# A change to a kernel

A Trainium2 kernel in raw Bass. Each change is traced through the code before it is run; then its result is given, and at the end why.

## The inputs

From the reference program:

~~~python
kernel_name = 'mk_seq_postln_d4_jaxref_r8_6eb67b'
~~~

The reference program's inputs, by name, type and shape:

~~~text
L0_attn_x: float32 [16, 256, 128]
L0_attn_Wq: float32 [128, 128]
L0_attn_bq: float32 [128]
L0_attn_Wk: float32 [128, 128]
L0_attn_bk: float32 [128]
L0_attn_Wv: float32 [128, 128]
L0_attn_bv: float32 [128]
L0_attn_Wo: float32 [128, 128]
L0_attn_bo: float32 [128]
L0_ffn_router_w: float32 [128, 8]
L0_ffn_w1: float32 [8, 128, 512]
L0_ffn_b1: float32 [8, 512]
L0_ffn_w2: float32 [8, 512, 128]
L0_ffn_b2: float32 [8, 128]
L1_attn_W: float32 [384, 128]
L1_attn_b: float32 [384]
L1_ffn_W_r: float32 [128, 128]
L1_ffn_W_k: float32 [128, 128]
L1_ffn_W_v: float32 [128, 128]
L1_ffn_mu_r: float32 [128]
L1_ffn_mu_k: float32 [128]
L2_attn_Wq: float32 [128, 128]
L2_attn_Wk: float32 [128, 128]
L2_attn_Wv: float32 [128, 128]
L2_attn_Wo: float32 [128, 128]
L2_ffn_W_r: float32 [128, 128]
L2_ffn_W_k: float32 [128, 128]
L2_ffn_W_v: float32 [128, 128]
L2_ffn_mu_r: float32 [128]
L2_ffn_mu_k: float32 [128]
L3_attn_W_q: float32 [128, 64]
L3_attn_W_k: float32 [128, 64]
L3_attn_W_v: float32 [128, 64]
L3_attn_W_o: float32 [64, 128]
L3_ffn_gate_w: float32 [16, 128]
L3_ffn_w1: float32 [16, 128, 512]
L3_ffn_w2: float32 [16, 512, 128]
~~~

## The kernel

This version passes the check below. Parts that the changes do not touch are left out, as marked.

~~~python
from contextlib import ExitStack
import numpy as np
import concourse.bass as bass
from concourse import mybir
P = 128
D = 128
SEQS = 16
S = 256
TILES = SEQS * S // P
HEADS = 16
DH = D // HEADS
SLOTS = 4
EPS = 1e-5
E0 = 8
F = 512
FC = F // P
CAP0 = SEQS * S
ROOM0 = CAP0 + S
GROUPS0 = 2 * SEQS + E0 - 1
# ... lines 20 to 25 stand in the diff
U32 = mybir.dt.uint32
ALU = mybir.AluOpType
ACT = mybir.ActivationFunctionType
AX = mybir.AxisListType
# ... lines 30 to 33 left out
class Seq:
    def __init__(self, n, slot, least, turn):
        self.n, self.slot, self.least, self.turn = n, slot, least, turn
    def back(self, k):
        return self.n - (k if isinstance(self.n, int) else min(k, self.least))
def sweep(eng, lags, step, n=SEQS, lead=0):
    def peeled(s):
        step(lambda k: Seq(s - k, (s - k) % SLOTS, s - k, (s - k) // SLOTS) if 0 <= s - k < n else None)
    first = lags - 1 + lead
    full = n - first
    for s in range(first):
        peeled(s)
    with eng.Fori(0, full // SLOTS) as i:
        for c in range(SLOTS):
            s0 = first + c
            step(lambda k: Seq(SLOTS * i + (s0 - k), (s0 - k) % SLOTS, s0 - k,
                               i + (s0 - k) // SLOTS))
    for s in range(first + full // SLOTS * SLOTS, n + lags - 1):
        peeled(s)
# ... lines 53 to 56 left out
        self.res, self.res_sb = slots("res", [P, 2, D]), sem("res_sb" + name)
# ... lines 58 to 64 left out
def wait(eng, sem, n):
    if isinstance(n, int) and n <= 0:
        return
    eng.wait_ge(sem, n)
def wait_apart(eng, sem, n, passed):
    wait(eng, sem, n)
    eng.sem_inc(passed, 1)
def post_norm_stack(nc, x, mats, cols, rows, router0, pack0,
                    w_l3, wo_l3, gate, pack3, out):
    with ExitStack() as ctx:
        def sb(name, shape, dt=F32, at=ctx):
            return at.enter_context(nc.sbuf_tensor(name, shape, dt))
        def sem(name):
            return ctx.enter_context(nc.semaphore(name))
        xg = sb("xg", [P, TILES, D])
# ... lines 80 to 83 left out
        ident = sb("ident", [P, P])
        ident16 = sb("ident16", [P, P], BF16)
        ones = sb("ones", [P, P])
        upto = sb("upto", [P, 2, P])
        hide_k = sb("hide_k", [P, P], BF16)
# ... lines 89 to 101 stand in the diff
        LD = 64
        rw0 = sb("rw0", [P, E0])
        rw3 = sb("rw3", [P, E3])
        wl = sb("wl", [P, 3, LD])
        wo = sb("wo", [P, D])
        iota_e = sb("iota_e", [P, EM])
        iota_g = sb("iota_g", [P, NG])
        base0 = sb("base0", [P, 2, E0])
        base3 = sb("base3", [P, 2, E3])
# ... lines 111 to 117 stand in the diff
        lg = [sb(f"lg{i}", [P, 2, EM]) for i in range(2)]
        top = [sb(f"top{i}", [P, 2, 8]) for i in range(2)]
        topi = [sb(f"topi{i}", [P, 2, 8], U32) for i in range(2)]
# ... lines 121 to 125 left out
        pick = [sb(f"pick{i}", [P, 2, 2, EM]) for i in range(2)]
        pl = [sb(f"pl{i}", [P, 4, 2]) for i in range(2)]
# ... lines 128 to 134 stand in the diff
        run = [sb(f"run{i}", [P, EM]) for i in range(2)]
        with ExitStack() as mem:
# ... lines 137 to 153 left out
        p0 = psum("p0", [P, 512])
# ... lines 155 to 158 left out
        passed = sem("passed")
        consts = sem("consts")
# ... lines 161 to 166 left out
        x_loaded = [sem(f"x_loaded{i}") for i in range(SLOTS)]
        xt_ps = sem("xt_ps")
# ... lines 169 to 198 left out
        CONSTS = 11
        cleared = sem("cleared")
        xr_loaded = [sem(f"xr_loaded{i}") for i in range(SLOTS)]
# ... lines 202 to 210 left out
        def load_x(sp, q, done, normed):
            if normed == "mixed":
                wait_apart(sp, mixed.ln_x, 2 * (q.n + 1), passed)
            else:
                if normed:
                    wait_apart(sp, ln_x, 2 * (normed - SEQS + q.n + 1), passed)
                else:
                    sp.wait_ge(x_first, 16)
# ... lines 219 to 229 stand in the diff
        def norm_stats(dve, q, done, of=None):
            of = of or every
            dve.wait_ge(of.res_sb, done + q.n + 1)
            for t in range(2):
                nc.vector.bn_stats(of.st[q.slot][:, t, :], of.res[q.slot][:, t, :]).then_inc(of.ln_st, 1)
            for t in range(2):
                wait_apart(dve, of.ln_st, 2 * (done + q.n) + 1 + t, passed)
                nc.vector.bn_aggr(of.mv[q.slot][:, t, :], of.st[q.slot][:, t, :]).then_inc(of.ln_mv, 1)
        def norm_rstd(pool, q, done, of=None):
            of = of or every
            wait_apart(pool, of.ln_mv, 2 * (done + q.n + 1), passed)
            nc.gpsimd.tensor_scalar(of.ve[q.slot][:, :, :], of.mv[q.slot][:, :, 1:2], EPS, None,
                                    ALU.add).then_inc(of.ln_ve, 1)
            pool.wait_ge(of.ln_ve, done + q.n + 1)
            nc.gpsimd.tensor_tensor(of.rstd[q.slot][:, :, :], of.ve[q.slot][:, :, :],
                                    half[:, :].unsqueeze(2), ALU.pow).then_inc(of.ln_rs, 1)
# ... lines 246 to 255 left out
        def heads_sync(sp, a, g, n, routed):
            def step(at):
# ... lines 258 to 264 left out
                if (q := at(1)):
# ... lines 266 to 268 left out
                    wait_apart(sp, to_scr, 16 * (a + q.n + 1), passed)
                    wait_apart(sp, ts_ps, 16 * (a + q.back(3)), passed)
                    sp.wait_ge(stack_zero, SLOTS * (2 if a == 0 else 3))
                    for first, n_rows in ((0, 24), (24, 16), (40, 8)):
                        src = scr[q.slot, 0:n_rows // DH, 0].rearrange("t (d h) k -> t d (h k)", h=HEADS)
                        sp.dma_start(qs[q.slot][first:first + n_rows, :, :].rearrange("r h k -> r (h k)"), src).then_inc(stacked[q.slot], 16)
                        src = scr[q.slot, 3 - n_rows // DH, 1].rearrange("(d h) k -> d (h k)", h=HEADS)
                        sp.dma_start(ks[q.slot][first:first + n_rows, :, :].rearrange("r h k -> r (h k)"),
                                     src.unsqueeze(0).to_broadcast([n_rows // DH, DH, HEADS * S])
                                     ).then_inc(stacked[q.slot], 16)
# ... lines 279 to 285 stand in the diff
                b, kt = j // 2, j % 2
                pe.wait_ge(stacked[q.slot], SPLITS * (a // SLOTS + q.turn + 1))
                pe.wait_ge(mrows[q.slot], 32 * (a // SLOTS + q.turn + 1))
# ... lines 289 to 335 left out
            def between(at, j, u):
# ... lines 337 to 371 left out
                if routed and (j, u) == (3, 0) and (q := at(5)):
# ... lines 373 to 376 left out
                    if at(4):
# ... lines 378 to 386 stand in the diff
                        if at(5):
                            pe.wait_ge(xrt_sb, at(5).n + 1)
                        ranks_tensor(pe, q, 0, E0, p0[:, S:S + 2 * E0])
                    if (q := at(5)):
# ... lines 391 to 394 left out
                        if at(4):
                            pe.wait_ge(res_sb, n_of(layer) + at(4).n + 1)
# ... lines 397 to 424 left out
            def step(at):
                for j in range(8):
                    for u in range(2):
                        if (q := at(2) if j >= T0 else at(3)):
                            scores_t(q, (j - T0) % 8, u)
                        if (q := at(1) if j >= M0 else at(2)):
                            scores_m(q, (j - M0) % 8, u)
                        between(at, j, u)
                    if (q := at(2) if j >= V0 else at(3)):
                        times_v(q, (j - V0) % 8)
# ... lines 435 to 579 left out
        def heads_pool(pool, a, n, layer, routed):
# ... lines 581 to 585 left out
            def step(at):
                if (q := at(4)):
# ... lines 588 to 594 stand in the diff
                    nc.gpsimd.tensor_tensor(rem[s][:, :, :], qk[s][:, :, :], parts[s][:, 0, :, :],
# ... lines 596 to 599 left out
                if layer == 0 and (q := at(3)):
# ... lines 601 to 603 left out
                    wait(pool, res_sb, q.back(3))
                    for t in range(2):
                        ins = nc.gpsimd.tensor_tensor(xb[q.slot][:, t:t + 1, :], xg[:, bass.ds(2 * q.n + t, 1), :],
# ... lines 607 to 613 stand in the diff
            kq = [sb(f"kq{i}", [P, 2, S], F32, mem) for i in range(2)]
# ... lines 615 to 660 left out
            def step(at):
                if (q := at(0)):
                    copy_xt(act, q, g)
                at = behind(at, 1)
                if (q := at(1)):
                    s = q.slot % 2
                    act.wait_ge(s1_nb, 2 * q.n + 2)
                    wait(act, y1_ps, q.back(1))
                    for t in range(2):
                        nc.scalar.activation(e1[s][:, t, :], (pt1, pm1)[s][:, t * S:t * S + S], ACT.Exp,
                                             bias=nb1[s][:, t:t + 1], scale=1.0 / D,
                                             accum_out=sum1[s][:, t:t + 1]).then_inc(e1_sb, 1)
                if (q := at(0)):
                    act.wait_ge(kq_ps, q.n + 1)
                    wait(act, s1_ps, q.back(1))
                    for i, b in enumerate(("bq1", "bk1")):
                        nc.scalar.activation(kq[q.slot % 2][:, i, :], p1[:, i * S:i * S + S], ACT.Identity,
                                             bias=col(b)).then_inc(kq_sb, 1)
            sweep(act, 6, step)
        def single_vector(dve, n):
# ... lines 681 to 749 left out
            def step(at):
                if (q := at(0)):
                    copy_xt(act, q, g)
                    act.wait_ge(xt_sb, g + q.n + 1)
                    wait(act, mix_sb, 2 * (a + q.back(1)))
                    for c in range(2):
                        nc.scalar.mul(before[q.slot % 2][:, c, :], xt[q.slot][:, 0:S],
                                      omu[:, 2 * layer - 2 + c:2 * layer - 1 + c]).then_inc(before_sb, 1)
                at = behind(at, 1)
                if (q := at(1)):
                    act.wait_ge(r_ps, a + q.n + 1)
                    nc.scalar.activation(rs[q.slot][:, :, :], p1[:, 0:S].rearrange("p (t d) -> p t d", t=2),
                                         ACT.Sigmoid).then_inc(r_sb, 1)
                    act.wait_ge(k_ps, a + q.n + 1)
                    wait(act, ka_sb, a + q.back(1))
                    nc.scalar.activation(kr[q.slot % 2][:, :], pt0[:, 0:S], ACT.Relu).then_inc(kr_sb, 1)
# ... lines 766 to 790 left out
            def step(at):
                at = behind(at, 1)
                if (q := at(1)):
                    s = q.slot % 2
                    pool.wait_ge(kr_sb, a + q.n + 1)
                    wait(pool, vf_ps, a + q.back(1))
                    nc.gpsimd.tensor_tensor(ka[s][:, :], kr[s][:, :], kr[s][:, :], ALU.mult).then_inc(ka_sb, 1)
                if (q := at(2)):
                    norm_rstd(pool, q, n)
            sweep(pool, 5, step)
        def norm_pool(pool, n, lags, lag):
            def step(at):
                if (q := at(lag)):
                    norm_rstd(pool, q, n)
# ... lines 805 to 901 left out
        def linear_vector(dve, n):
            def step(at):
# ... lines 904 to 941 left out
                if (q := at(2)):
# ... lines 943 to 947 left out
                    last.then_inc(res_sb, 1)
                    norm_stats(dve, q, n)
            sweep(dve, 5, step)
        def load_x_routed(sp, g, n, before, each):
            def step(at):
                if (q := at(0)):
                    wait_apart(sp, scattered[q.slot], before // SLOTS + each * q.turn, passed)
                    load_x(sp, q, g, n)
            sweep(sp, 3, step)
        def load_x_only(sp, lags, g, n):
            def step(at):
# ... lines 959 to 968 stand in the diff
        oh_sb, sel_sb, rank_ps, rank_sb, pick_sb, pl_sb = (sem(s) for s in (
# ... lines 970 to 972 left out
        zeroed = sem("zeroed")
        scattered = [sem(f"scattered{i}") for i in range(SLOTS)]
        def route_tensor(pe, a, g, E, rw):
            def step(at):
                if (q := at(0)):
                    wait(pe, xt_sb, g + q.n)
                    transpose_x(pe, q, g)
                if (q := at(1)):
                    ranks_tensor(pe, q, a, E, pt0)
                if (q := at(0)):
                    pe.wait_ge(xt_sb, g + q.n + 1)
                    wait(pe, lg_sb, a + q.n)
                    for t in range(2):
                        last = pe.matmul(p1[:, t * E:t * E + E], xt[q.slot][:, 1 + t * P:1 + t * P + P], rw[:, :],
                                         start=True, stop=True)
                    last.then_inc(lg_ps, 1)
            sweep(pe, 3, step)
        def route_scalar(act, a, g, E):
            def step(at):
                if (q := at(0)):
                    copy_xt(act, q, g)
                if (q := at(1)):
                    exp_gaps(act, q, a, E)
# ... lines 996 to 1030 left out
        def put(dve, q, a, E, choices, base, bank, part):
# ... lines 1032 to 1036 left out
            of_seq = bass.ds(2 * q.n, 2)
# ... lines 1038 to 1046 left out
            elif choices == 2:
                e2 = sm[s][:, 0, :]
                if part == 2:
# ... lines 1050 to 1052 left out
                    nc.vector.tensor_tensor(gs[s][:, :, 0:E], eg[s][:, :, 0:E], oh[s][:, 1, :, 0:E],
                                            ALU.mult).then_inc(wt_sb, 1)
                elif part == 3:
                    dve.wait_ge(rank_sb, k + 1)
                    for i in range(2):
                        nc.vector.tensor_tensor(pick[s][:, i, :, 0:E], oh[s][:, i, :, 0:E], rank[s][:, :, 0:E],
                                                ALU.mult).then_inc(pick_sb, 1)
                    dve.wait_ge(wt_sb, w0 + 1)
                    nc.vector.tensor_reduce(e2, gs[s][:, :, 0:E], AX.X, ALU.add).then_inc(wt_sb, 1)
                elif part == 4:
                    dve.wait_ge(pick_sb, 2 * (k + 1))
                    nc.vector.tensor_reduce(both, pick[s][:, :, :, 0:E], AX.X, ALU.add).then_inc(pl_sb, 1)
                    dve.wait_ge(wt_sb, w0 + 2)
                    nc.vector.tensor_scalar(sm[s][:, 1, :], e2, 1.0, None, ALU.add).then_inc(wt_sb, 1)
                elif part == 5:
# ... lines 1068 to 1075 stand in the diff
                    dve.wait_ge(wt_sb, w0 + 4)
                    nc.vector.tensor_tensor(weight[:, of_seq, 1:2], e2.unsqueeze(2), weight[:, of_seq, 0:1],
                                            ALU.mult).then_inc(wt_sb, 1)
            else:
                keep, lost, all_e, inv_e = (sm[s][:, i, :] for i in range(4))
                if part == 2:
                    dve.wait_ge(rank_ps, k + 1)
                    nc.vector.tensor_tensor(pick[s][:, 0, :, 0:E], oh[s][:, 0, :, 0:E], r,
                                            ALU.mult).then_inc(rank_sb, 1)
                    nc.vector.tensor_tensor(pick[s][:, 1, :, 0:E], oh[s][:, 0, :, 0:E], base[:, :, :],
                                            ALU.mult).then_inc(pick_sb, 1)
                    dve.wait_ge(eg_sb, k + 1)
                    nc.vector.tensor_reduce(all_e, eg[s][:, :, 0:E], AX.X, ALU.add).then_inc(wt_sb, 1)
                elif part == 3:
                    dve.wait_ge(rank_sb, k + 1)
                    dve.wait_ge(pick_sb, 2 * SEQS + q.n + 1)
                    nc.vector.tensor_reduce(both, pick[s][:, :, :, 0:E], AX.X, ALU.add).then_inc(pl_sb, 1)
                    dve.wait_ge(wt_sb, w0 + 1)
                    nc.vector.reciprocal(inv_e, all_e).then_inc(wt_sb, 1)
                elif part == 4:
                    dve.wait_ge(pl_sb, k + 1)
                    nc.vector.tensor_scalar(keep, pl[s][:, 0, :], float(CAP3), None, ALU.is_le).then_inc(wt_sb, 1)
                    nc.vector.scalar_tensor_tensor(pl[s][:, 2, :], pl[s][:, 0, :], float(CAP3), pl[s][:, 1, :],
                                                   ALU.min, ALU.add).then_inc(wt_sb, 1)
# ... lines 1100 to 1106 stand in the diff
                    dve.wait_ge(wt_sb, w0 + 6)
                    nc.vector.tensor_tensor(pl[s][:, 3, :], lost, keep, ALU.mult).then_inc(wt_sb, 1)
                elif part == 7:
                    dve.wait_ge(wt_sb, w0 + 7)
                    wait(dve, scattered[q.slot], 64 * (SEQS // SLOTS) + 32 * q.turn)
                    nc.vector.tensor_tensor(place[q.slot][:, 0, :], pl[s][:, 3, :], dump[:, of_seq],
                                            ALU.add).then_inc(place_sb, 1)
# ... lines 1114 to 1117 left out
            def step(at):
                for part in range(8):
                    if (q := at(0)):
                        choose(dve, q, a, E, choices, part)
                    if (q := at(1)):
                        put(dve, q, a, E, choices, base, pt0[:, 0:2 * E], part)
            sweep(dve, 3, step)
        def ranks_tensor(pe, q, a, E, bank):
            pe.wait_ge(sel_sb, a + q.n + 1)
            pe.wait_ge(seen_sb, a // SEQS + a + q.n + 1)
# ... lines 1128 to 1134 left out
        def exp_gaps(act, q, a, E):
# ... lines 1136 to 1153 stand in the diff
        up_i = sb("up_i", [P, E0], I32)
        grp_i = sb("grp_i", [P, E0], I32)
        grp = sb("grp", [P, E0])
        cum = sb("cum", [P, E0])
        past = sb("past", [P, NG, E0])
        spent = sb("spent", [P, NG, E0])
        g_e = sb("g_e", [P, NG])
        g_b = sb("g_b", [P, NG])
        g_j = sb("g_j", [P, NG])
# ... lines 1163 to 1173 stand in the diff
        def list_tensor(pe):
            pe.wait_ge(seen_sb, SEQS + 1)
            pe.wait_ge(lg_sb, SEQS)
            pe.matmul(p1[:, 0:E0], ones16[:, :], seen[0][:, 0:E0], start=True, stop=True).then_inc(count_ps, 1)
        def list_vector(dve):
            done = [0]
            def chain(ins):
                done[0] += 1
                ins.then_inc(list_sb, 1)
                dve.wait_ge(list_sb, done[0])
# ... lines 1184 to 1194 left out
            chain(v.tensor_tensor(spent[:, :, :], past[:, :, :], grp[:, :].unsqueeze(1).to_broadcast([P, NG, E0]),
                                  ALU.mult))
            chain(v.tensor_reduce(g_b[:, :], spent[:, :, :], AX.X, ALU.add))
            chain(v.tensor_tensor(g_j[:, :], iota_g[:, :], g_b[:, :], ALU.subtract))
            chain(v.tensor_scalar(g_o[:, :], g_j[:, :], float(S), None, ALU.mult))
            chain(v.scalar_tensor_tensor(g_b[:, :], g_e[:, :], float(ROOM0), g_o[:, :], ALU.mult, ALU.add))
            chain(v.tensor_copy(g_off[:, :], g_b[:, :]))
# ... lines 1202 to 1287 stand in the diff
                                  start=True, stop=True).then_inc(he_ps, 1)
                if (q := at(2)):
                    wait(pe, yt_sb, a + q.n)
# ... lines 1291 to 1295 left out
                if (q := at(3)):
                    pe.wait_ge(yt_sb, a + q.n + 1)
                    wait(pe, ye_sb, a + q.n)
# ... lines 1299 to 1302 left out
        def experts_scalar(act, a, T, n, biased):
            hb = [pt0, pt1, pm0, pm1]
            def step(at):
                if (q := at(1)):
                    wait(act, yt_ps, a + q.back(1))
                    for c in range(FC):
                        act.wait_ge(he_ps, 4 * (a + q.n) + c + 1)
                        nc.scalar.activation(he[q.slot % 2][:, c, 0:T], hb[c][:, 0:T], ACT.Gelu_apprx_tanh,
                                             bias=we[q.slot][:, B1_AT + c:B1_AT + c + 1] if biased else zero_col[:, :]
                                             ).then_inc(he_sb, 1)
# ... lines 1313 to 1323 stand in the diff
                    if biased:
                        nc.vector.tensor_scalar(yt[q.slot % 2][:, 0:T], po0[:, 0:T], we[q.slot][:, B2_AT:B2_AT + 1],
                                                None, ALU.add).then_inc(yt_sb, 1)
                    else:
# ... lines 1328 to 1376 stand in the diff
                            nc.vector.scalar_tensor_tensor(part[q.slot % 2][:, t:t + 1, :], yr[q.slot][:, t, 0:1, :],
                                                           wrow[q.slot][:, t, 0:1], src[:, t:t + 1, :],
                                                           ALU.mult, ALU.add).then_inc(part_sb, 1)
                        dve.wait_ge(part_sb, 2 * (q.n + 1))
                        src = part[q.slot % 2][:, :, :]
                    for t in range(2):
                        last = nc.vector.scalar_tensor_tensor(mixed.res[q.slot][:, t:t + 1, :],
                                                              yr[q.slot][:, t, choices - 1:choices, :],
                                                              wrow[q.slot][:, t, choices - 1:choices],
                                                              src[:, t:t + 1, :], ALU.mult, ALU.add)
                    last.then_inc(mixed.res_sb, 1)
# ... lines 1388 to 1400 stand in the diff
        @block.sync
        def _(sp):
            sp.dma_start(xg[:, 0:2 * FIRST, :], x[0:2 * FIRST].rearrange("t p d -> p t d")).then_inc(x_first, 16)
            sp.dma_start(wm[:, :, :], mats.rearrange("p (m d) -> p m d", d=D)).then_inc(w_in, 16)
            sp.dma_start(cv[:, :], cols).then_inc(w_in, 16)
            sp.dma_start(row1[:, :], rows).then_inc(w_in, 16)
# ... lines 1407 to 1411 left out
            sp.dma_start(xg[:, 2 * FIRST:, :], x[2 * FIRST:].rearrange("t p d -> p t d")).then_inc(x_in, 16)
# ... lines 1413 to 1424 stand in the diff
            load_x_only(sp, 4, 5 * N, 5 * N)
            load_x_routed(sp, 6 * N, 6 * N, 64 * N, 32)
            experts_sync(sp, NG, False)
            store_out(sp, N)
        @block.tensor
        def _(pe):
            pe.wait_ge(w_in, W_IN)
            pe.wait_ge(consts, CONSTS)
# ... lines 1433 to 1457 left out
        def _(dve):
            for i in range(SLOTS):
# ... lines 1460 to 1462 left out
                nc.vector.memset(ks[i][MAX_AT:MAX_AT + 3, :, :].rearrange("p h k -> p (h k)").bitcast(F32),
                                 float(np.uint32(0x3F803F80).view(np.float32))).then_inc(consts_v, 1)
            dve.wait_ge(w_in, W_IN)
            nc.vector.tensor_scalar(omu[:, :], cv[:, COLS.index("mr1"):COLS.index("mr1") + 4], -1.0, 1.0,
                                    ALU.mult, ALU.add).then_inc(consts_v, 1)
# ... lines 1468 to 1474 left out
            count_from_zero()
# ... lines 1476 to 1482 stand in the diff
            linear_vector(dve, 5 * N)
# ... lines 1484 to 1497 stand in the diff
            for t in (upto[:, 0, :], upto16[:, :]):
                g.affine_select(out=t, in_=t, compare_op=ALU.is_ge, fill=0.0, base=0,
                                pattern=[[1, P]], channel_multiplier=-1).then_inc(consts, 1)
            g.affine_select(out=hide_k[:, :], in_=hide_k[:, :], compare_op=ALU.is_ge, fill=HIDE, base=0,
                            pattern=[[1, P]], channel_multiplier=-1).then_inc(consts, 1)
            g.affine_select(out=hide_q[:, :], in_=hide_q[:, :], compare_op=ALU.is_ge, fill=HIDE, base=0,
                            pattern=[[-1, P]], channel_multiplier=1).then_inc(consts, 1)
            ig = {"allow_small_or_imprecise_dtypes": True}
            g.iota(iota_e[:, :], [[1, EM]], base=0, channel_multiplier=0, **ig).then_inc(consts, 1)
            g.iota(iota_g[:, :], [[1, NG]], base=0, channel_multiplier=0, **ig).then_inc(consts, 1)
# ... lines 1508 to 1521 stand in the diff
    import concourse.bacc as _bacc
# ... lines 1523 to 1566 left out
~~~

## The check

Each version is built for the chip and then run in the instruction-level simulator with its race detector on. The run must end, and the outputs must be finite and agree with the reference within bounds. A version can fail by a data race, a semaphore race, a deadlock, NaN or inf, wrong values, a read of memory that it has not written, or a refusal by the build. The simulator fills memory that was never written with NaN and refuses most reads of bytes that still belong to an earlier tile.

## Change 1, to the kernel above

~~~diff
--- before.py
+++ after.py
@@ -20,6 +20,8 @@
 E3 = 16
 CAP3 = 320
 HIDE = -1e30
+RW = D + 4
+SPARE = SLOTS * 4 * P
 F32 = mybir.dt.float32
 BF16 = mybir.dt.bfloat16
 I32 = mybir.dt.int32
@@ -89,13 +91,13 @@
         hide_q = sb("hide_q", [P, P], BF16)
         half = sb("half", [P, 2])
         omu = sb("omu", [P, 4])
-        xs = [sb(f"xs{i}", [P, 2, D]) for i in range(SLOTS)]
+        xs = [sb(f"xs{i}", [P, 2, RW]) for i in range(SLOTS)]
         xt = [sb(f"xt{i}", [P, 1 + S]) for i in range(SLOTS)]
         every = Norm(sb, sem, "")
         mixed = Norm(sb, sem, "_m")
         res, res_sb, ln_x = every.res, every.res_sb, every.ln_x
         zero_col = sb("zero_col", [P, 1])
-        xr = [sb(f"xr{i}", [P, 2, D]) for i in range(SLOTS)]
+        xr = [sb(f"xr{i}", [P, 2, 2, RW]) for i in range(SLOTS)]
         xrt = [sb(f"xrt{i}", [P, S]) for i in range(2)]
         EM = max(E0, E3)
         NG = GROUPS0 + 1
@@ -111,7 +113,8 @@
         dump = sb("dump", [P, TILES])
         upto16 = sb("upto16", [P, P], BF16)
         ones16 = sb("ones16", [P, P], BF16)
-        zt = sb("zt", [P, CAP3])
+        zt = sb("zt", [P, CAP3 * RW // P])
+        spare = sb("spare", [P, SLOTS, 4])
         STACK, MAX_AT = 48, 96
         ks = [sb(f"ks{i}", [MAX_AT + 3, HEADS, S], BF16) for i in range(SLOTS)]
         va = [sb(f"va{i}", [P, 2, HEADS, 32]) for i in range(SLOTS)]
@@ -128,7 +131,6 @@
         gap = [sb(f"gap{i}", [P, 2, EM]) for i in range(2)]
         eg = [sb(f"eg{i}", [P, 2, EM]) for i in range(2)]
         place = [sb(f"place{i}", [P, 2, 2], U32) for i in range(SLOTS)]
-        places = sb("places", [P, TILES, 2], U32)
         weight = sb("weight", [P, TILES, 2])
         sm = [sb(f"sm{i}", [P, 4, 2]) for i in range(2)]
         gs = [sb(f"gs{i}", [P, 2, EM]) for i in range(2)]
@@ -219,11 +221,11 @@
                     if not (isinstance(q.n, int) and q.n < FIRST):
                         sp.wait_ge(x_in, 16)
             wait_apart(sp, xt_ps, done + q.back(3), passed)
-            sp.dma_start(xs[q.slot][:, :, :], xg[:, bass.ds(2 * q.n, 2), :]).then_inc(x_loaded[q.slot], 16)
+            sp.dma_start(xs[q.slot][:, :, 0:D], xg[:, bass.ds(2 * q.n, 2), :]).then_inc(x_loaded[q.slot], 16)
         def transpose_x(pe, q, done):
             pe.wait_ge(x_loaded[q.slot], 16 * (done // SLOTS + q.turn + 1))
-            pe.transpose(p0[:, 0:P], xs[q.slot][:, 0, :], ident[:, :])
-            pe.transpose(p0[:, P:S], xs[q.slot][:, 1, :], ident[:, :]).then_inc(xt_ps, 1)
+            pe.transpose(p0[:, 0:P], xs[q.slot][:, 0, 0:D], ident[:, :])
+            pe.transpose(p0[:, P:S], xs[q.slot][:, 1, 0:D], ident[:, :]).then_inc(xt_ps, 1)
         def copy_xt(act, q, done):
             act.wait_ge(xt_ps, done + q.n + 1)
             nc.scalar.copy(xt[q.slot][:, 1:1 + S], p0[:, 0:S]).then_inc(xt_sb, 1)
@@ -279,7 +281,9 @@
                 if routed and (q := at(5)):
                     wait_apart(sp, ln_x, 2 * (n + q.n + 1), passed)
                     wait_apart(sp, scattered[q.slot], 64 * q.turn, passed)
-                    sp.dma_start(xr[q.slot][:, :, :], xg[:, bass.ds(2 * q.n, 2), :]).then_inc(xr_loaded[q.slot], 16)
+                    for c in range(2):
+                        sp.dma_start(xr[q.slot][:, c, :, 0:D], xg[:, bass.ds(2 * q.n, 2), :]
+                                     ).then_inc(xr_loaded[q.slot], 16)
             sweep(sp, 6, step, lead=SLOTS if routed else 0)
         def heads_tensor(pe, a, g, causal, layer, routed):
             def scores_t(q, j, u):
@@ -378,9 +382,9 @@
                         pe.wait_ge(ont_sb, a + at(4).n + 1)
                     if at(7):
                         pe.wait_ge(rank_sb, at(7).n + 1)
-                    pe.wait_ge(xr_loaded[q.slot], 16 * (q.turn + 1))
-                    for t in range(2):
-                        last = pe.transpose(p0[:, t * P:t * P + P], xr[q.slot][:, t, :], ident[:, :])
+                    pe.wait_ge(xr_loaded[q.slot], 32 * (q.turn + 1))
+                    for t in range(2):
+                        last = pe.transpose(p0[:, t * P:t * P + P], xr[q.slot][:, 0, t, 0:D], ident[:, :])
                     last.then_inc(xrt_ps, 1)
                 if routed and (j, u) == (4, 1):
                     if (q := at(6)):
@@ -588,7 +592,8 @@
                     norm_rstd(pool, q, n)
                 if routed and (q := at(7)):
                     wait_apart(pool, place_sb, q.n + 1, passed)
-                    scatter(pool, q, 0, xr, xs0)
+                    number(pool, q, 0, xr[q.slot][:, :, :, D:D + 1])
+                    scatter(pool, q, 0, xr[q.slot][:, 0], xs0)
                 if (q := at(0)):
                     s = q.slot % 2
                     pool.wait_ge(parts_act, 2 * (a + q.n) + 1)
@@ -607,7 +612,7 @@
                                                       row("bo0").unsqueeze(1), ALU.add)
                     ins.then_inc(xb_sb, 1)
                 if routed and (q := at(7)):
-                    scatter(pool, q, 1, xr, xs0)
+                    scatter(pool, q, 1, xr[q.slot][:, 1], xs0)
             sweep(pool, 8 if routed else 5, step)
         pt0, pt1, pm0, pm1, po0, po1 = (b[:, i, :] for b in (pt, pm, po) for i in range(2))
         with ExitStack() as mem:
@@ -959,10 +964,10 @@
                 if (q := at(0)):
                     load_x(sp, q, g, n)
             sweep(sp, lags, step)
-        xs0 = nc.dram_tensor("sorted0", (E0 * ROOM0 + 8 * S, D), F32).ap()
-        ys0 = nc.dram_tensor("result0", (NG * S, D), F32).ap()
-        xs3 = nc.dram_tensor("sorted3", (E3 * CAP3 + SEQS * S, D), F32).ap()
-        ys3 = nc.dram_tensor("result3", (E3 * CAP3, D), F32).ap()
+        xs0 = nc.dram_tensor("sorted0", (E0 * ROOM0 + 8 * S, RW), F32).ap()
+        yd0 = nc.dram_tensor("result0", (SPARE + 2 * SEQS * S, D), F32).ap()
+        xs3 = nc.dram_tensor("sorted3", (E3 * CAP3 + SEQS * S, RW), F32).ap()
+        yd3 = nc.dram_tensor("result3", (SPARE + SEQS * S, D), F32).ap()
         DUMP = E3 * CAP3
         lg_ps, lg_sb, seen_sb, top_sb, topi_sb, topf_sb = (sem(s) for s in (
             "lg_ps", "lg_sb", "seen_sb", "top_sb", "topi_sb", "topf_sb"))
@@ -1068,8 +1073,6 @@
                     dve.wait_ge(pl_sb, k + 1)
                     wait(dve, scattered[q.slot], 64 * q.turn)
                     nc.vector.tensor_copy(place[q.slot][:, :, :], pl[s][:, 0:2, :]).then_inc(place_sb, 1)
-                    nc.vector.tensor_copy(places[:, of_seq, :].rearrange("p t c -> p c t"),
-                                          pl[s][:, 0:2, :]).then_inc(places_sb, 1)
                     dve.wait_ge(wt_sb, w0 + 3)
                     nc.vector.reciprocal(weight[:, of_seq, 0:1], sm[s][:, 1, :].unsqueeze(2)).then_inc(wt_sb, 1)
                 elif part == 6:
@@ -1100,7 +1103,6 @@
                 elif part == 5:
                     dve.wait_ge(wt_sb, w0 + 4)
                     nc.vector.tensor_tensor(lost, pl[s][:, 2, :], dump[:, of_seq], ALU.subtract).then_inc(wt_sb, 1)
-                    nc.vector.tensor_copy(places[:, of_seq, 0:1], pl[s][:, 2, :].unsqueeze(2)).then_inc(places_sb, 1)
                     nc.vector.tensor_tensor(weight[:, of_seq, 0:1], inv_e.unsqueeze(2), keep.unsqueeze(2),
                                             ALU.mult).then_inc(wt_sb, 1)
                 elif part == 6:
@@ -1136,18 +1138,22 @@
             s = q.slot % 2
             act.wait_ge(gap_sb, 2 * (a + q.n + 1))
             nc.scalar.activation(eg[s][:, :, 0:E], gap[s][:, :, 0:E], ACT.Exp).then_inc(eg_sb, 1)
-        def scatter(pool, q, i, rows_of, rows):
+        numbered = sem("numbered")
+        def number(pool, q, a, ids):
+            nc.gpsimd.tensor_scalar(ids, ids, float(SLOTS * S), None, ALU.add).then_inc(numbered, 1)
+            wait_apart(pool, numbered, a + q.n + 1, passed)
+        def scatter(pool, q, i, tile, rows):
             for t in range(2):
                 pool.indirect_dma_start(
                     out=rows, out_offset=bass.IndirectOffsetOnAxis(ap=place[q.slot][:, i, t:t + 1], axis=0),
-                    in_=rows_of[q.slot][:, t, :], in_offset=None).then_inc(scattered[q.slot], 16)
-        sel2_sb, places_sb = sem("sel2_sb"), sem("places_sb")
-        def route_pool(pool, a, choices, rows):
+                    in_=tile[:, t, :], in_offset=None).then_inc(scattered[q.slot], 16)
+        sel2_sb = sem("sel2_sb")
+        def route_pool(pool, a, rows):
             def step(at):
                 if (q := at(2)):
                     wait_apart(pool, place_sb, a + q.n + 1, passed)
-                    for i in range(choices):
-                        scatter(pool, q, i, xs, rows)
+                    number(pool, q, a, xs[q.slot][:, :, D:D + 1])
+                    scatter(pool, q, 0, xs[q.slot], rows)
             sweep(pool, 3, step)
         count_f = sb("count_f", [P, E0])
         count_i = sb("count_i", [P, E0], I32)
@@ -1163,11 +1169,6 @@
         g_o = sb("g_o", [P, NG])
         g_exp = sb("g_exp", [P, NG], I32)
         g_off = sb("g_off", [P, NG], I32)
-        delta = sb("delta", [P, E0])
-        ends = sb("ends", [P, E0])
-        place_f = sb("place_f", [P, 2 * TILES])
-        shift = sb("shift", [P, 2 * TILES, E0])
-        moved = sb("moved", [P, 2 * TILES])
         count_ps, list_sb = sem("count_ps"), sem("list_sb")
         tails = sem("tails")
         LIST = 16
@@ -1202,86 +1203,69 @@
             chain(v.tensor_scalar(g_j[:, :], g_e[:, :], float(E0 - 1), None, ALU.min))
             chain(v.tensor_copy(g_exp[:, :], g_j[:, :]))
             assert done[0] == LIST
-            chain(v.tensor_scalar(delta[:, :], grp[:, :], float(S), -float(ROOM0), ALU.mult, ALU.add))
-            chain(v.tensor_scalar(ends[:, :], iota_e[:, 0:E0], float(ROOM0), float(ROOM0), ALU.mult, ALU.add))
-            flat = places[:, :, :].rearrange("p t c -> p (t c)")
-            wide = [P, 2 * TILES, E0]
-            chain(v.tensor_copy(place_f[:, :], flat))
-            chain(v.tensor_tensor(shift[:, :, :], ends[:, :].unsqueeze(1).to_broadcast(wide),
-                                  place_f[:, :].unsqueeze(2).to_broadcast(wide), ALU.is_le))
-            chain(v.tensor_tensor(shift[:, :, :], shift[:, :, :], delta[:, :].unsqueeze(1).to_broadcast(wide), ALU.mult))
-            chain(v.tensor_reduce(moved[:, :], shift[:, :, :], AX.X, ALU.add))
-            chain(v.tensor_tensor(flat, place_f[:, :], moved[:, :], ALU.add))
         def list_sync(sp):
             sp.wait_ge(list_sb, 1)
             for e in range(E0):
                 c = sp.value_load(count_i[0:1, e:e + 1], min_val=0, max_val=CAP0)
                 sp.dma_start(xs0[bass.ds(c + e * ROOM0, S), :].rearrange("(p r) d -> p (r d)", p=P),
-                             zt[:, 0:2 * D]).then_inc(tails, 16)
+                             zt[:, 0:2 * RW]).then_inc(tails, 16)
         W2_AT, B1_AT, B2_AT = F, F + FC * D, F + FC * D + FC
         we = [sb(f"we{i}", [P, B2_AT + 1]) for i in range(SLOTS)]
-        xe = [sb(f"xe{i}", [P, 4, D]) for i in range(SLOTS)]
+        xe = [sb(f"xe{i}", [P, 4, RW]) for i in range(SLOTS)]
+        to_row = [sb(f"to_row{i}", [P, 4], U32) for i in range(SLOTS)]
+        to_row_sb = sem("to_row_sb")
         xet = [sb(f"xet{i}", [P, CAP3]) for i in range(2)]
         he = [sb(f"he{i}", [P, FC, CAP3]) for i in range(2)]
         yt = [sb(f"yt{i}", [P, CAP3]) for i in range(2)]
         ye = [sb(f"ye{i}", [P, 4, D]) for i in range(SLOTS)]
         xet_ps, xet_sb, he_ps, he_sb, yt_ps, yt_sb, ye_ps, ye_sb = (sem(s) for s in (
             "xet_ps", "xet_sb", "he_ps", "he_sb", "yt_ps", "yt_sb", "ye_ps", "ye_sb"))
-        rows_in_sb = [sem(f"rows_in_sb{i}") for i in range(SLOTS)]
-        weights_in = [sem(f"weights_in{i}") for i in range(SLOTS)]
+        grp_in = [sem(f"grp_in{i}") for i in range(SLOTS)]
         grp_out = [sem(f"grp_out{i}") for i in range(SLOTS)]
+        IN = 16 * 2
         def pieces(T):
             k = next(k for k in range(1, T) if T % k == 0 and T // k <= P)
             return k, T // k
         def experts_sync(sp, a, first):
+            if first:
+                sp.wait_ge(tails, 16 * E0)
+                sp.wait_ge(zeroed, 16)
+                sp.wait_ge(list_sb, LIST)
+                for s in scattered:
+                    sp.wait_ge(s, 64 * SEQS // SLOTS)
+            else:
+                for s in scattered:
+                    sp.wait_ge(s, (64 + 32) * SEQS // SLOTS)
+                sp.wait_ge(zeroed, 32)
             T = S if first else CAP3
             k, m = pieces(T)
-            rows_in, rows_out = (xs0, ys0) if first else (xs3, ys3)
+            rows_in = xs0 if first else xs3
             packed, width = (pack0, B2_AT + 1) if first else (pack3, B1_AT)
-            def load_weights(slot, e):
-                sp.dma_start(we[slot][:, 0:width], packed[bass.ds(e, 1)].rearrange("e p w -> p (e w)")
-                             ).then_inc(weights_in[slot], 16)
-            if first:
-                sp.wait_ge(list_sb, LIST)
-            else:
-                for i in range(SLOTS):
-                    load_weights(i, i)
-            for s in scattered:
-                sp.wait_ge(s, 64 * SEQS // SLOTS if first else (64 + 32) * SEQS // SLOTS)
-            if first:
-                sp.wait_ge(tails, 16 * E0)
-            sp.wait_ge(zeroed, 16 if first else 32)
             def step(at):
                 if (q := at(0)):
                     if first:
+                        e = sp.value_load(g_exp[0:1, bass.ds(q.n, 1)], min_val=0, max_val=E0 - 1)
                         r = sp.value_load(g_off[0:1, bass.ds(q.n, 1)], min_val=0, max_val=E0 * ROOM0 + 7 * S)
                     else:
-                        r = q.n * CAP3
-                    wait_apart(sp, xet_ps, a + q.back(3), passed)
+                        e, r = q.n, q.n * CAP3
+                    wait_apart(sp, yt_sb, a + q.back(3), passed)
                     sp.dma_start(xe[q.slot][0:m, 0:k, :], rows_in[bass.ds(r, T), :].rearrange("(p t) d -> p t d", t=k)
-                                 ).then_inc(rows_in_sb[q.slot], 16)
-                if (q := at(1)) and (first or not (isinstance(q.n, int) and q.n < SLOTS)):
-                    e = sp.value_load(g_exp[0:1, bass.ds(q.n, 1)], min_val=0, max_val=E0 - 1) if first else q.n
-                    wait_apart(sp, yt_sb, a + q.back(3), passed)
-                    load_weights(q.slot, e)
-                if (q := at(6)):
-                    wait_apart(sp, ye_sb, a + q.n + 1, passed)
-                    sp.dma_start(rows_out[bass.ds(q.n * T, T), :].rearrange("(p t) d -> p t d", t=k),
-                                 ye[q.slot][0:m, 0:k, :]).then_inc(grp_out[q.slot], 16)
-            sweep(sp, 7, step, NG if first else E3, lead=0 if first else SLOTS - 1)
+                                 ).then_inc(grp_in[q.slot], 16)
+                    sp.dma_start(we[q.slot][:, 0:width], packed[bass.ds(e, 1)].rearrange("e p w -> p (e w)")
+                                 ).then_inc(grp_in[q.slot], 16)
+            sweep(sp, 1, step, NG if first else E3, lead=SLOTS)
         def experts_tensor(pe, a, T, n):
             hb = [pt0, pt1, pm0, pm1]
             k, m = pieces(T)
             def step(at):
                 if (q := at(0)):
                     wait(pe, xet_sb, a + q.n)
-                    pe.wait_ge(rows_in_sb[q.slot], 16 * (a // SLOTS + q.turn + 1))
+                    pe.wait_ge(grp_in[q.slot], IN * (a // SLOTS + q.turn + 1))
                     for i in range(k):
-                        last = pe.transpose(p0[:, i * m:i * m + m], xe[q.slot][0:m, i, :], ident[0:m, 0:m])
+                        last = pe.transpose(p0[:, i * m:i * m + m], xe[q.slot][0:m, i, 0:D], ident[0:m, 0:m])
                     last.then_inc(xet_ps, 1)
                 if (q := at(1)):
                     pe.wait_ge(xet_sb, a + q.n + 1)
-                    pe.wait_ge(weights_in[q.slot], 16 * (a // SLOTS + q.turn + 1))
                     for c in range(FC):
                         wait(pe, he_sb, 4 * (a + q.back(1)) + c + 1)
                         pe.matmul(hb[c][:, 0:T], we[q.slot][:, c * P:c * P + P], xet[q.slot % 2][:, 0:T],
@@ -1313,11 +1297,15 @@
             sweep(act, 4, step, n)
         def experts_vector(dve, a, T, n, biased):
             k, m = pieces(T)
+            outs = 0 if a == 0 else OUTS0
             def step(at):
                 if (q := at(0)):
                     dve.wait_ge(xet_ps, a + q.n + 1)
                     wait(dve, he_ps, 4 * (a + q.back(1)))
                     nc.vector.tensor_copy(xet[q.slot % 2][:, 0:T], p0[:, 0:T]).then_inc(xet_sb, 1)
+                    wait(dve, grp_out[q.slot], outs + 16 * k * q.turn)
+                    nc.vector.tensor_tensor(to_row[q.slot][0:m, 0:k].unsqueeze(2), xe[q.slot][0:m, 0:k, D:D + 1],
+                                            spare[0:m, q.slot, 0:k].unsqueeze(2), ALU.max).then_inc(to_row_sb, 1)
                 if (q := at(2)):
                     dve.wait_ge(yt_ps, a + q.n + 1)
                     wait(dve, ye_ps, a + q.back(1))
@@ -1328,49 +1316,62 @@
                         nc.vector.tensor_copy(yt[q.slot % 2][:, 0:T], po0[:, 0:T]).then_inc(yt_sb, 1)
                 if (q := at(3)):
                     dve.wait_ge(ye_ps, a + q.n + 1)
-                    wait(dve, grp_out[q.slot], 16 * (a // SLOTS + q.turn))
+                    wait(dve, grp_out[q.slot], outs + 16 * k * q.turn)
                     nc.vector.tensor_copy(ye[q.slot][0:m, 0:k, :],
                                           po1[0:m, 0:k * D].rearrange("p (t d) -> p t d", t=k)).then_inc(ye_sb, 1)
             sweep(dve, 4, step, n, lead=0 if a else SLOTS)
-        at_row = [sb(f"at_row{i}", [P, 2, 2], U32) for i in range(SLOTS)]
         wrow = [sb(f"wrow{i}", [P, 2, 2]) for i in range(SLOTS)]
         yr = [sb(f"yr{i}", [P, 2, 2, D]) for i in range(SLOTS)]
         part = [sb(f"part{i}", [P, 2, D]) for i in range(2)]
-        row_at, wrow_sb, part_sb = (sem(s) for s in ("row_at", "wrow_sb", "part_sb"))
+        wrow_sb, part_sb = sem("wrow_sb"), sem("part_sb")
         gathered = [sem(f"gathered{i}") for i in range(SLOTS)]
-        def gather_pool(pool, a, choices, rows, outs_done, then=None):
+        OUTS0 = 16 * 2 * NG // SLOTS
+        OUTS3 = 16 * 4 * E3 // SLOTS
+        def experts_pool(pool, a, T, n, rows):
+            k, m = pieces(T)
+            if a:
+                pool.wait_ge(zeroed, 48)
+            def step(at):
+                if (q := at(3)):
+                    pool.wait_ge(to_row_sb, a + q.n + 1)
+                    wait_apart(pool, ye_sb, a + q.n + 1, passed)
+                    for i in range(k):
+                        pool.indirect_dma_start(
+                            out=rows, out_offset=bass.IndirectOffsetOnAxis(ap=to_row[q.slot][0:m, i:i + 1], axis=0),
+                            in_=ye[q.slot][0:m, i, :], in_offset=None).then_inc(grp_out[q.slot], 16)
+            sweep(pool, 4, step, n, lead=0 if a else SLOTS)
+        def combine_sync(sp, a, choices, rows, outs_done, lags, then):
             for s in grp_out:
-                pool.wait_ge(s, outs_done // SLOTS)
+                sp.wait_ge(s, outs_done)
+            def step(at):
+                if (q := at(0)):
+                    wait_apart(sp, mixed.res_sb, a + q.back(3), passed)
+                    for c in range(choices):
+                        sp.dma_start(yr[q.slot][:, :, c, :],
+                                     rows[bass.ds(SPARE + c * SEQS * S + q.n * S, S), :].rearrange("(t p) d -> p t d", p=P)
+                                     ).then_inc(gathered[q.slot], 16)
+                then(at)
+            sweep(sp, lags, step)
+        def combine_pool(pool, a, then=None):
             def step(at):
                 if then:
                     then(behind(at, 6))
                 if (q := at(3)):
                     norm_rstd(pool, q, a, mixed)
-                if (q := at(1)):
-                    pool.wait_ge(row_at, a + q.n + 1)
-                    wait_apart(pool, mixed.res_sb, a + q.back(3), passed)
-                    for t in range(2):
-                        for i in range(choices):
-                            pool.indirect_dma_start(
-                                out=yr[q.slot][:, t, i, :], out_offset=None, in_=rows,
-                                in_offset=bass.IndirectOffsetOnAxis(ap=at_row[q.slot][:, t, i:i + 1], axis=0)
-                            ).then_inc(gathered[q.slot], 16)
             sweep(pool, 12 if then else 5, step)
-        def gather_vector(dve, a, choices, got, then=None):
+        def combine_vector(dve, a, choices, got, then=None):
             def step(at):
                 if then:
                     then(behind(at, 6))
                 if (q := at(4)):
                     norm_apply(dve, q, a, mixed)
                 if (q := at(0)):
-                    wait(dve, gathered[q.slot], got // SLOTS + 32 * choices * q.turn)
-                    nc.vector.tensor_copy(at_row[q.slot][:, :, 0:choices],
-                                          places[:, bass.ds(2 * q.n, 2), 0:choices]).then_inc(row_at, 1)
+                    wait(dve, mixed.res_sb, a + q.back(3))
                     nc.vector.tensor_copy(wrow[q.slot][:, :, 0:choices],
                                           weight[:, bass.ds(2 * q.n, 2), 0:choices]).then_inc(wrow_sb, 1)
                 if (q := at(2)):
                     dve.wait_ge(wrow_sb, a + q.n + 1)
-                    dve.wait_ge(gathered[q.slot], got // SLOTS + 32 * choices * (q.turn + 1))
+                    dve.wait_ge(gathered[q.slot], got // SLOTS + 16 * choices * (q.turn + 1))
                     src = xg[:, bass.ds(2 * q.n, 2), :]
                     if choices == 2:
                         for t in range(2):
@@ -1388,13 +1389,18 @@
                     norm_stats(dve, q, a, mixed)
             sweep(dve, 12 if then else 5, step)
         def store_out(sp, n):
-            def step(at):
-                if (q := at(4)):
+            def then(at):
+                if (q := at(6)):
                     sp.wait_ge(mixed.ln_x, 2 * (n + q.n + 1))
                     sp.dma_start(out[bass.ds(2 * q.n, 2)].rearrange("t p d -> p t d"),
                                  xg[:, bass.ds(2 * q.n, 2), :]).then_inc(out_done, 16)
-            sweep(sp, 5, step)
+            combine_sync(sp, n, 1, yd3, OUTS0 + OUTS3, 7, then)
             sp.wait_ge(out_done, 16 * SEQS)
+        def load_x_combined(sp, g):
+            def then(at):
+                if (q := at(4)):
+                    load_x(sp, q, g, "mixed")
+            combine_sync(sp, 0, 2, yd0, OUTS0, 5, then)
         N = SEQS
         CONSTS_V = 4 * SLOTS + 1
         block = ctx.enter_context(nc.Block())
@@ -1413,12 +1419,14 @@
             heads_sync(sp, 0, 0, 0, True)
             sp.wait_ge(consts, CONSTS)
             sp.dma_start(xs0[E0 * ROOM0:E0 * ROOM0 + 8 * S, :].rearrange("(e p r) d -> p e (r d)", p=P, e=8),
-                         zt[:, 0:2 * D].unsqueeze(1).to_broadcast([P, 8, 2 * D])).then_inc(zeroed, 16)
+                         zt[:, 0:2 * RW].unsqueeze(1).to_broadcast([P, 8, 2 * RW])).then_inc(zeroed, 16)
             list_sync(sp)
             experts_sync(sp, 0, True)
             sp.dma_start(xs3[0:E3 * CAP3, :].rearrange("n d -> (n d)").rearrange("(e p k) -> p e k", p=P, e=E3),
-                         zt[:, :].unsqueeze(1).to_broadcast([P, E3, CAP3])).then_inc(zeroed, 16)
-            load_x_only(sp, 4, N, "mixed")
+                         zt[:, :].unsqueeze(1).to_broadcast([P, E3, CAP3 * RW // P])).then_inc(zeroed, 16)
+            sp.dma_start(yd3[SPARE:SPARE + SEQS * S, :].rearrange("n d -> (n d)").rearrange("(e p k) -> p e k", p=P, e=SEQS),
+                         zt[:, 0:2 * D].unsqueeze(1).to_broadcast([P, SEQS, 2 * D])).then_inc(zeroed, 16)
+            load_x_combined(sp, N)
             load_x_only(sp, 4, 2 * N, 2 * N)
             heads_sync(sp, N, 3 * N, 3 * N, False)
             load_x_only(sp, 4, 4 * N, 4 * N)
@@ -1476,7 +1484,7 @@
             heads_vector(dve, 0, 0, False, 0, True)
             list_vector(dve)
             experts_vector(dve, 0, S, NG, True)
-            gather_vector(dve, 0, 2, 0, then=single_vector(dve, N))
+            combine_vector(dve, 0, 2, 0, then=single_vector(dve, N))
             mixing_vector(dve, 0, 2 * N, 2 * N, 1)
             heads_vector(dve, N, 3 * N, True, 2, False)
             mixing_vector(dve, N, 4 * N, 4 * N, 2)
@@ -1484,14 +1492,15 @@
             dve.wait_ge(wt_sb, 5 * N)
             route_vector(dve, N, E3, 1, base3)
             experts_vector(dve, NG, CAP3, E3, False)
-            gather_vector(dve, N, 1, 64 * N)
+            combine_vector(dve, N, 1, 32 * N)
         @block.gpsimd
         def _(pool):
             g = nc.gpsimd
             for t, v in ((ident, 0.0), (ones, 1.0), (upto, 1.0), (hide_k, 0.0), (hide_q, 0.0), (half, -0.5),
                          (zt, 0.0), (zero_col, 0.0), (ones16, 1.0), (upto16, 1.0), (ident16, 0.0)):
                 g.memset(t[tuple([slice(None)] * len(t.shape))], v).then_inc(cleared, 1)
-            pool.wait_ge(cleared, 11)
+            CLEARED = 11
+            pool.wait_ge(cleared, CLEARED)
             for t in (ident, ident16):
                 g.affine_select(out=t[:, :], in_=t[:, :], compare_op=ALU.not_equal, fill=1.0, base=0,
                                 pattern=[[-1, P]], channel_multiplier=1).then_inc(consts, 1)
@@ -1508,14 +1517,27 @@
             g.iota(dump[:, :], [[P, TILES]], base=DUMP, channel_multiplier=1, **ig).then_inc(consts, 1)
             g.iota(base0[:, :, :], [[0, 2], [ROOM0, E0]], base=-1, channel_multiplier=0, **ig).then_inc(consts, 1)
             g.iota(base3[:, :, :], [[0, 2], [CAP3, E3]], base=-1, channel_multiplier=0, **ig).then_inc(consts, 1)
+            for i in range(SLOTS):
+                g.memset(xr[i][:, :, :, D:], 0.0).then_inc(cleared, 1)
+                g.memset(xs[i][:, :, D:], 0.0).then_inc(cleared, 1)
+            pool.wait_ge(cleared, CLEARED + 2 * SLOTS)
+            for i in range(SLOTS):
+                g.iota(xr[i][:, :, :, D:D + 1], [[SEQS * S, 2], [P, 2], [0, 1]], base=SPARE + (i - SLOTS) * S,
+                       channel_multiplier=1, **ig).then_inc(consts, 1)
+                g.iota(xs[i][:, :, D:D + 1], [[P, 2], [0, 1]], base=SPARE + (i - SLOTS) * S,
+                       channel_multiplier=1, **ig).then_inc(consts, 1)
+            g.iota(spare[:, :, :], [[4 * P, SLOTS], [P, 4]], base=0, channel_multiplier=1, **ig).then_inc(consts, 1)
+            pool.wait_ge(consts, CONSTS + 2 * SLOTS + 1)
             heads_pool(pool, 0, 0, 0, True)
-            gather_pool(pool, 0, 2, ys0, 16 * NG, then=lambda at: (q := at(4)) and norm_rstd(pool, q, N))
+            experts_pool(pool, 0, S, NG, yd0)
+            combine_pool(pool, 0, then=lambda at: (q := at(4)) and norm_rstd(pool, q, N))
             mixing_pool(pool, 0, 2 * N)
             heads_pool(pool, N, 3 * N, 2, False)
             mixing_pool(pool, N, 4 * N)
             norm_pool(pool, 5 * N, 5, 3)
-            route_pool(pool, N, 1, xs3)
-            gather_pool(pool, N, 1, ys3, 16 * (NG + E3))
+            route_pool(pool, N, xs3)
+            experts_pool(pool, NG, CAP3, E3, yd3)
+            combine_pool(pool, N)
 _INS = ["x", "mats", "cols", "rows", "router0", "pack0", "w_l3", "wo_l3", "gate", "pack3"]
 def kernel(**inputs):
     import numpy as _np
~~~

### Trace

1. Hunks in order.
 - `RW = 132` and `SPARE = 2048` are added.
 - `xs` grows to `[P,2,132]`, `xr` to `[P,2,2,132]`, `zt` to 330 columns. `spare` is added and `places` removed.
 - `load_x` and `transpose_x` use columns `0:D`.
 - `heads_sync` loads `xr` twice, so `xr_loaded` rises 32 per turn.
 - Pool calls `number` before `scatter`.
 - DRAM: `xs0`/`xs3` widen, and `yd0`/`yd3` replace `ys0`/`ys3`.
 - Both `places` writes, and the shift block in `list_vector`, go.
 - `experts_sync` merges its semaphores into `grp_in` and drops the store.
 - `experts_vector` computes `to_row`; `experts_pool` scatters `ye`.
 - `combine_sync/pool/vector` replace the gathers.
 - SP adds a third DMA on `zeroed`, and Pool adds memsets and iotas.

2. Shapes. 320*132/128 = 330, so `zt` fits the `xs3` clear: 5120*132/(16*128) = 330. The tails use 2*132 = 264 of it. The `yd3` clear is 4096*128/(16*128) = 256 = `2 * D`. All agree.

3. Ids. `xr[i]` gets base 2048+(i-4)*256, pattern 4096 per choice, 128 per t, 1 per partition. `number` adds 1024 at each use: sequence 0 gives 2048, sequence 4 gives 3072, sequence 15 (slot 3, four additions) gives 2048-256+4096 = 5888 = 2048+15*256. `yd0` has 2048+8192 rows, so choice 1 ends at 10239, in bounds. `xs` follows the same rule, and its ids are touched only in `route_pool`.

4. Can `number` overwrite an id that the previous scatter is still reading? For layer 0, `place_sb` n+1 is raised after `wait(dve, scattered[q.slot], 64 * q.turn)`, and Pool waits on `place_sb` first. For layer 3 the wait is `64 * (SEQS // SLOTS) + 32 * q.turn`. The write is then followed by `wait_apart(pool, numbered, a + q.n + 1, passed)`, so the scatter sees it. Closed.

5. Initial bytes. Memsets cover `D:` of `xr` and `xs`; `pool.wait_ge(cleared, CLEARED + 2 * SLOTS)` precedes the iotas, and Pool waits for 20 on `consts` before `heads_pool`. Early `xs` loads touch `0:D` only. DVE reads `spare` only in `experts_vector`, after layer 0 work that depends on Pool's `heads_pool`. Waits at `CONSTS` = 11 are met by the earlier Pool instructions, which precede the new ones on that engine, with a wait on `cleared` in between.

6. `xr_loaded`: both DMAs of a turn are awaited together at `32 * (q.turn + 1)`. The next turn's DMAs wait for `scattered` at `64 * q.turn`, which follows the transposes. No partial count is used. The choice 1 scatter inherits the load through PE, the ranks and `place_sb`.

7. Expert rows. S=256 gives k=2, m=128; 320 gives k=4, m=80. Both `xe` and `ye` hold row p*k+t, so `to_row[p,i]` matches. Empty rows have id 0, and `ALU.max` with `spare` gives slot*512+i*128+p, below 2048 and apart between slots. Tails and the eight overflow blocks are zeroed at the full RW width, so ids there are 0.

8. `grp_in`: two DMAs per group, awaited as `IN` = 32. Slot reuse waits for `yt_sb` at n-3, meaning group n-4 has finished with `we`; its `to_row` read of `xe` is earlier on DVE. `to_row` and `ye` rewrites wait for `grp_out` at `outs + 16 * k * q.turn`. NG = 40, so OUTS0 = 16*2*10 = 320 per slot; OUTS3 = 16*4*4 = 256. These match the scatter counts.

9. Could the combine deadlock? SP at step s issues sequence s after `mixed.res_sb` reaches s-3, then waits for `mixed.ln_x` of s-4. DVE applies s-4 at its step s, needing `gathered` only up to s-2. SP has issued those. `store_out` waits for s-6, looser still. `gathered` counts 32 per turn in layer 0, reaching 128 per slot = `32 * N // 4`, then 16 per turn. Both choices are awaited as a whole. Closed.

10. Removed waits. The shift block had only its own chain, and its consumer `places` is gone. `weight` is still written before later waits on `list_sb` (16 remain) or `wt_sb`. Dropped layer 3 tokens read zeroed `yd3` rows with weight 0. Whether hidden lines add a wait cannot be seen.

11. `zeroed`. Layer 0 issues one DMA, and `experts_sync(sp, 0, True)` waits for 16 before anything else increments. Then SP issues the `xs3` clear, and directly after it the `yd3` clear, both `.then_inc(zeroed, 16)`, with no wait between. Pending values go from 16 to 48. Who waits, and for what?
 - Pool: `pool.wait_ge(zeroed, 48)`, the full count, is sound.
 - SP in layer 3: `sp.wait_ge(zeroed, 32)`, unchanged from when only two DMAs existed.

12. Does 32 still identify the `xs3` clear? The Trainium skill's DMA page says a DMA's 16 increments come from engines finishing independently, that completion is not FIFO per issuing engine, and that two DMAs in flight on one semaphore can meet a wait with a mixture. So 16 from the first plus 16 from the `yd3` clear, or eight from each, gives 32 while the `xs3` clear is unfinished.

13. Does another line order the two clears before that wait? `combine_sync` waits on `grp_out` and `mixed.res_sb`, not on `zeroed`. The `scattered` waits before it come from Pool DMAs issued in `route_pool`; Pool's wait for 48 stands after `route_pool`, in `experts_pool`, and SP does not wait on anything behind it. No printed line closes it. The earlier code issued its second clear only after a wait for 16, so its 32 was the full count.

14. Weighing. Ids, rows, slot reuse and counts hold. The fault is the wait at 32 among three increments of 16, two of them unordered. It is present in the program order on every schedule; stale `xs3` bytes need an unlucky timing, since the clears run several layers earlier. The forecast is therefore that the race detector reports a semaphore race on `zeroed`; wrong values are unlikely to come first.

Verdict before the run: it fails with a semaphore race (chance of passing: 20 in 100).

### Result

The version passed the check. It also gave the right result on a Trainium2 chip.

## Why change 1 passed

A near version read memory that it had not written, or went out of bounds:

~~~text
RuntimeError: Attempt to read data for sbuf tensor spare (id: 252) accessed memory that's potentially conflicting with
  - qs3 (line 78, 
~~~

From that version to this one:

~~~diff
--- before.py
+++ after.py
@@ -115,4 +115,5 @@
         ones16 = sb("ones16", [P, P], BF16)
         zt = sb("zt", [P, CAP3 * RW // P])
+        spare = sb("spare", [P, SLOTS, 4])
         STACK, MAX_AT = 48, 96
         ks = [sb(f"ks{i}", [MAX_AT + 3, HEADS, S], BF16) for i in range(SLOTS)]
@@ -1214,5 +1215,4 @@
         to_row = [sb(f"to_row{i}", [P, 4], U32) for i in range(SLOTS)]
         to_row_sb = sem("to_row_sb")
-        spare = sb("spare", [P, SLOTS, 4])
         xet = [sb(f"xet{i}", [P, CAP3]) for i in range(2)]
         he = [sb(f"he{i}", [P, FC, CAP3]) for i in range(2)]
~~~

The easiest place to break was `spare`. Pool fills it once, with `g.iota(spare[:, :, :], [[4 * P, SLOTS], [P, 4]]`, before `heads_pool`. DVE reads it only in `experts_vector`, after the whole head layer, so its bytes must stay its own in between.

`spare = sb("spare", [P, SLOTS, 4])` after `zt` does that. It stands ahead of `with ExitStack() as mem:` and defaults to `at=ctx`, so nothing allocated later can share its address.

In the near version the same line stood after `to_row`, where bytes given up by the head buffers are handed out again. The message names `spare` against `qs3`: likely the early iota was followed by the head layer's use of `qs3` on those bytes, and the read in `ALU.max` was refused. The lines allocating `qs` are not printed; that they came from `mem` is inferred from the overlap. `to_row` may stay late because DVE writes it after the heads.

The message reports the shared bytes, and the code fits it: no semaphore preserves a value that is written before another tensor uses the same bytes and read after that use.

The wait at 32 on `zeroed` also holds, through the later `x_loaded` loads.

The trace in hindsight. Step 13 went wrong: "No printed line closes it." It weighed the waits on `zeroed`, `grp_out`, `mixed.res_sb` and `scattered`, but passed over SP's later loads, which order the clears. After both clears SP issues, in `load_x`, 128-partition loads with `.then_inc(x_loaded[q.slot], 16)`. PE waits for the full count before `xt_ps`, and SP waits on `xt_ps` at `q.back(3)`, long before layer 3.

The Trainium skill's DMA page says that each engine's increment lands only after every earlier write from that engine, and that 128 partitions use all 16. A full load count therefore implies that both clears, and their increments, have landed: `zeroed` is 48 when SP tests 32. Of step 12's two mixtures, eight from each is possible only for a wait soon after the clears. Sixteen from the `yd3` clear with the `xs3` clear unfinished is not possible, because both clears span 128 partitions and each engine's increment lands after its earlier writes. Step 14 rests on step 13, so the fault that it names on every schedule is not there. The passing version still has that 32, made harmless by this chain.

Step 5 checked who writes `spare` and when, but not where it is allocated relative to `mem`; the `sb` default and the `with` line show it.

To carry over. For a constant written early and read late, check that its allocation stands outside and ahead of any scope whose bytes are reused in between. Before calling a partial DMA count a race, look for later full-width DMAs from the same issuer whose full count is awaited before it.
